# Phase A reshuffle: inner-head sums bank, deferred return of sums to token layout, and the per-step job tables

A Trainium2 kernel in Tile, reviewed for correctness before it was run.

## The reference

~~~python
import numpy as np
import jax
import jax.numpy as jnp
def _softmax(x, axis=-1):
    return jax.nn.softmax(x, axis=axis)
def _gelu(x):
    return jax.nn.gelu(x, approximate=True)
def _silu(x):
    return jax.nn.silu(x)
def _sigmoid(x):
    return jax.nn.sigmoid(x)
def _layernorm(x, axis=-1, eps=1e-05):
    m = jnp.mean(x, axis=axis, keepdims=True)
    v = jnp.var(x, axis=axis, keepdims=True)
    return (x - m) / jnp.sqrt(v + eps)
def _scatter_add(tgt, idx, src, axis=0):
    return tgt.at[idx].add(src)
def _segment_sum(src, seg, n):
    return jax.ops.segment_sum(src, seg, n)
kernel_name = 'mk_seq_postln_d1_jaxref_r4_43dfb8'
def setup_inputs(seed: int=0):
    np.random.seed(seed)
    _w = jnp.asarray
    def _L0_attn_setup():
        import jax, jax.numpy as jnp
        import numpy as np
        B, S, D = (4, 512, 256)
        H, C = (16, 64)
        HID = H * C
        key = jax.random.key(seed)
        ks = jax.random.split(key, 9)
        scale = 0.02
        return {'x': jax.random.normal(ks[0], (B, S, D), dtype=jnp.float32), 'Wq': jax.random.normal(ks[1], (D, HID), dtype=jnp.float32) * scale, 'bq': jnp.zeros((HID,), dtype=jnp.float32), 'Wk': jax.random.normal(ks[2], (D, HID), dtype=jnp.float32) * scale, 'bk': jnp.zeros((HID,), dtype=jnp.float32), 'Wv': jax.random.normal(ks[3], (D, HID), dtype=jnp.float32) * scale, 'bv': jnp.zeros((HID,), dtype=jnp.float32), 'Wo': jax.random.normal(ks[4], (HID, D), dtype=jnp.float32) * scale, 'bo': jnp.zeros((D,), dtype=jnp.float32)}
    _L0_attn_in = _L0_attn_setup()
    def _L0_ffn_setup():
        import jax, jax.numpy as jnp
        import numpy as np
        D = 256
        H = 4
        HD = D // H
        E = 8
        FF = 1024
        CAP_FACTOR = 1.0
        def _ln(x, g, b, eps=1e-05):
            mu = jnp.mean(x, -1, keepdims=True)
            v = jnp.mean((x - mu) ** 2, -1, keepdims=True)
            return (x - mu) * jax.lax.rsqrt(v + eps) * g + b
        def _mha(x, w, b, ow, ob):
            L, N, _ = x.shape
            qkv = x @ w.T + b
            q, k, v = jnp.split(qkv, 3, axis=-1)
            rh = lambda t: t.reshape(L, N, H, HD).transpose(1, 2, 0, 3)
            q, k, v = (rh(q), rh(k), rh(v))
            scores = jnp.einsum('nhld,nhmd->nhlm', q, k) / np.float32(np.sqrt(HD))
            attn = jax.nn.softmax(scores, axis=-1)
            o = jnp.einsum('nhlm,nhmd->nhld', attn, v).transpose(2, 0, 1, 3).reshape(L, N, D)
            return o @ ow.T + ob
        def _moe(x, wg, w1, b1, w2, b2):
            L, N, _ = x.shape
            S = L * N
            cap = int(CAP_FACTOR * S) // E
            xf = x.reshape(S, D)
            gates = jax.nn.softmax(xf @ wg, axis=-1)
            idx = jnp.argmax(gates, axis=-1)
            mask1 = jax.nn.one_hot(idx, E, dtype=x.dtype)
            loc = jnp.sum((jnp.cumsum(mask1, 0) - 1.0) * mask1, -1).astype(jnp.int32)
            keep = loc < cap
            gate_val = jnp.take_along_axis(gates, idx[:, None], -1)[:, 0]
            slot = jnp.where(keep, idx.astype(jnp.int32) * cap + loc, E * cap)
            disp = jnp.zeros((E * cap, D), x.dtype).at[slot].set(xf, mode='drop')
            disp = disp.reshape(E, cap, D)
            h = jnp.einsum('ecd,edf->ecf', disp, w1) + b1[:, None, :]
            y = (jnp.einsum('ecf,efd->ecd', h, w2) + b2[:, None, :]).reshape(E * cap, D)
            out = jnp.where(keep[:, None], gate_val[:, None] * y[jnp.minimum(slot, E * cap - 1)], 0.0)
            return out.reshape(L, N, D)
        key = jax.random.key(seed)
        ks = jax.random.split(key, 8)
        L, N = (256, 16)
        s = 0.02
        return {'x': jax.random.normal(ks[0], (L, N, D), jnp.float32), 'in_proj_w': jax.random.normal(ks[1], (3 * D, D), jnp.float32) * s, 'in_proj_b': jnp.zeros((3 * D,), jnp.float32), 'out_proj_w': jax.random.normal(ks[2], (D, D), jnp.float32) * s, 'out_proj_b': jnp.zeros((D,), jnp.float32), 'ln1_g': jnp.ones((D,), jnp.float32), 'ln1_b': jnp.zeros((D,), jnp.float32), 'ln2_g': jnp.ones((D,), jnp.float32), 'ln2_b': jnp.zeros((D,), jnp.float32), 'wg': jax.random.normal(ks[3], (D, E), jnp.float32) * s, 'w1': jax.random.normal(ks[4], (E, D, FF), jnp.float32) * s, 'b1': jnp.zeros((E, FF), jnp.float32), 'w2': jax.random.normal(ks[5], (E, FF, D), jnp.float32) * s, 'b2': jnp.zeros((E, D), jnp.float32)}
    _L0_ffn_in = _L0_ffn_setup()
    _d = {'L0_attn_x': _L0_attn_in['x'], 'L0_attn_Wq': _L0_attn_in['Wq'], 'L0_attn_bq': _L0_attn_in['bq'], 'L0_attn_Wk': _L0_attn_in['Wk'], 'L0_attn_bk': _L0_attn_in['bk'], 'L0_attn_Wv': _L0_attn_in['Wv'], 'L0_attn_bv': _L0_attn_in['bv'], 'L0_attn_Wo': _L0_attn_in['Wo'], 'L0_attn_bo': _L0_attn_in['bo'], 'L0_ffn_in_proj_w': _L0_ffn_in['in_proj_w'], 'L0_ffn_in_proj_b': _L0_ffn_in['in_proj_b'], 'L0_ffn_out_proj_w': _L0_ffn_in['out_proj_w'], 'L0_ffn_out_proj_b': _L0_ffn_in['out_proj_b'], 'L0_ffn_ln1_g': _L0_ffn_in['ln1_g'], 'L0_ffn_ln1_b': _L0_ffn_in['ln1_b'], 'L0_ffn_ln2_g': _L0_ffn_in['ln2_g'], 'L0_ffn_ln2_b': _L0_ffn_in['ln2_b'], 'L0_ffn_wg': _L0_ffn_in['wg'], 'L0_ffn_w1': _L0_ffn_in['w1'], 'L0_ffn_b1': _L0_ffn_in['b1'], 'L0_ffn_w2': _L0_ffn_in['w2'], 'L0_ffn_b2': _L0_ffn_in['b2']}
    _x0 = _d['L0_attn_x']
    _d['L0_attn_x'] = jax.random.normal(jax.random.fold_in(jax.random.key(seed), 1), (8, 1024, 256), dtype=_x0.dtype)
    del _x0
    return _d
def reference(L0_attn_x, L0_attn_Wq, L0_attn_bq, L0_attn_Wk, L0_attn_bk, L0_attn_Wv, L0_attn_bv, L0_attn_Wo, L0_attn_bo, L0_ffn_in_proj_w, L0_ffn_in_proj_b, L0_ffn_out_proj_w, L0_ffn_out_proj_b, L0_ffn_ln1_g, L0_ffn_ln1_b, L0_ffn_ln2_g, L0_ffn_ln2_b, L0_ffn_wg, L0_ffn_w1, L0_ffn_b1, L0_ffn_w2, L0_ffn_b2):
    def _L0_attn_ref(x, Wq, bq, Wk, bk, Wv, bv, Wo, bo):
        import jax, jax.numpy as jnp
        import numpy as np
        B, S, D = (4, 512, 256)
        H, C = (16, 64)
        HID = H * C
        b, s, _ = x.shape
        inv_sqrt_c = jnp.asarray(1.0 / C ** 0.5, dtype=x.dtype)
        Q = (x @ Wq + bq).reshape(b, s, H, C) * inv_sqrt_c
        K = (x @ Wk + bk).reshape(b, s, H, C)
        V = (x @ Wv + bv).reshape(b, s, H, C)
        scores = jnp.einsum('bshq,bshk->bshqk', Q, K)
        mask = jnp.triu(jnp.ones((C, C), dtype=bool), 1)
        scores = jnp.where(mask, jnp.asarray(-jnp.inf, scores.dtype), scores)
        w = jax.nn.softmax(scores, axis=-1)
        attn = jnp.einsum('bshqk,bshk->bshq', w, V)
        attn = attn.reshape(b, s, HID)
        return attn @ Wo + bo
    def _L0_ffn_ref(x, in_proj_w, in_proj_b, out_proj_w, out_proj_b, ln1_g, ln1_b, ln2_g, ln2_b, wg, w1, b1, w2, b2):
        import jax, jax.numpy as jnp
        import numpy as np
        D = 256
        H = 4
        HD = D // H
        E = 8
        FF = 1024
        CAP_FACTOR = 1.0
        def _ln(x, g, b, eps=1e-05):
            mu = jnp.mean(x, -1, keepdims=True)
            v = jnp.mean((x - mu) ** 2, -1, keepdims=True)
            return (x - mu) * jax.lax.rsqrt(v + eps) * g + b
        def _mha(x, w, b, ow, ob):
            L, N, _ = x.shape
            qkv = x @ w.T + b
            q, k, v = jnp.split(qkv, 3, axis=-1)
            rh = lambda t: t.reshape(L, N, H, HD).transpose(1, 2, 0, 3)
            q, k, v = (rh(q), rh(k), rh(v))
            scores = jnp.einsum('nhld,nhmd->nhlm', q, k) / np.float32(np.sqrt(HD))
            attn = jax.nn.softmax(scores, axis=-1)
            o = jnp.einsum('nhlm,nhmd->nhld', attn, v).transpose(2, 0, 1, 3).reshape(L, N, D)
            return o @ ow.T + ob
        def _moe(x, wg, w1, b1, w2, b2):
            L, N, _ = x.shape
            S = L * N
            cap = int(CAP_FACTOR * S) // E
            xf = x.reshape(S, D)
            gates = jax.nn.softmax(xf @ wg, axis=-1)
            idx = jnp.argmax(gates, axis=-1)
            mask1 = jax.nn.one_hot(idx, E, dtype=x.dtype)
            loc = jnp.sum((jnp.cumsum(mask1, 0) - 1.0) * mask1, -1).astype(jnp.int32)
            keep = loc < cap
            gate_val = jnp.take_along_axis(gates, idx[:, None], -1)[:, 0]
            slot = jnp.where(keep, idx.astype(jnp.int32) * cap + loc, E * cap)
            disp = jnp.zeros((E * cap, D), x.dtype).at[slot].set(xf, mode='drop')
            disp = disp.reshape(E, cap, D)
            h = jnp.einsum('ecd,edf->ecf', disp, w1) + b1[:, None, :]
            y = (jnp.einsum('ecf,efd->ecd', h, w2) + b2[:, None, :]).reshape(E * cap, D)
            out = jnp.where(keep[:, None], gate_val[:, None] * y[jnp.minimum(slot, E * cap - 1)], 0.0)
            return out.reshape(L, N, D)
        y1 = _ln(x + _mha(x, in_proj_w, in_proj_b, out_proj_w, out_proj_b), ln1_g, ln1_b)
        y2 = _ln(y1 + _moe(y1, wg, w1, b1, w2, b2), ln2_g, ln2_b)
        return y2
    x = L0_attn_x
    x = _layernorm(x + _L0_attn_ref(x, L0_attn_Wq, L0_attn_bq, L0_attn_Wk, L0_attn_bk, L0_attn_Wv, L0_attn_bv, L0_attn_Wo, L0_attn_bo), axis=-1)
    x = _layernorm(x + _L0_ffn_ref(x, L0_ffn_in_proj_w, L0_ffn_in_proj_b, L0_ffn_out_proj_w, L0_ffn_out_proj_b, L0_ffn_ln1_g, L0_ffn_ln1_b, L0_ffn_ln2_g, L0_ffn_ln2_b, L0_ffn_wg, L0_ffn_w1, L0_ffn_b1, L0_ffn_w2, L0_ffn_b2), axis=-1)
    return x
_drawn_inputs = setup_inputs
def setup_inputs(seed=0):
    import zlib
    import numpy as np
    out = dict(_drawn_inputs(seed))
    spreads = {'L0_attn_bq': (0.0, 0.8),
     'L0_attn_bk': (0.0, 0.8),
     'L0_attn_bv': (0.0, 0.461),
     'L0_attn_bo': (0.0, 0.1),
     'L0_ffn_in_proj_b': (0.0, 0.48),
     'L0_ffn_out_proj_b': (0.0, 0.1),
     'L0_ffn_ln1_g': (1.0, 0.2),
     'L0_ffn_ln1_b': (0.0, 0.1),
     'L0_ffn_ln2_g': (1.0, 0.2),
     'L0_ffn_ln2_b': (0.0, 0.1),
     'L0_ffn_b1': (0.0, 0.8),
     'L0_ffn_b2': (0.0, 0.8)}
    factors = {'L0_attn_Wq': 8.0,
     'L0_attn_Wk': 8.0,
     'L0_ffn_in_proj_w': 2.893,
     'L0_ffn_wg': 2.727,
     'L0_ffn_w1': 2.956,
     'L0_ffn_w2': 2.824}
    for name, (base, spread) in spreads.items():
        noise = np.random.default_rng([zlib.crc32(name.encode()), seed]).standard_normal(out[name].shape)
        drawn = base * np.exp(spread * noise) if base else spread * noise
        out[name] = jnp.asarray(drawn.astype(out[name].dtype))
    for name, factor in factors.items():
        out[name] = (out[name] * factor).astype(out[name].dtype)
    return out
~~~

## The kernel before

This version passed the check below.

Parts that the change does not touch are left out, as marked.

~~~python
from contextlib import ExitStack
import concourse.bass as bass
import concourse.tile as tile
from concourse import mybir
from concourse.masks import make_identity, make_upper_triangular
from concourse._compat import with_exitstack
FP = mybir.dt.float32
BF = mybir.dt.bfloat16
I32 = mybir.dt.int32
ET = mybir.EngineType
AF = mybir.ActivationFunctionType
ALU = mybir.AluOpType
AX = mybir.AxisListType
PSUM = bass.MemoryType.PSUM
P = 128
D = 256
DC = D // P
H1, C1 = 16, 64
HID = H1 * C1
L, N = 8, 1024
NT = L * N // P
NJ = N // P
E, FF = 8, 1024
FC = FF // P
CAP = L * N // E
PB = P // L
HW2 = 64
RW = 2 * D + 1
EARLY = 2
EPS = 1e-5
MASKED = 1e30
@with_exitstack
def fused_kernel(ctx: ExitStack, tc: tile.TileContext, a: dict, out: bass.AP):
    nc = tc.nc
    const = ctx.enter_context(tc.tile_pool(name="const", bufs=1))
    small = ctx.enter_context(tc.tile_pool(name="small", bufs=4))
    ident = const.tile([P, P], FP, name="ident")
    make_identity(nc, ident)
    mhalf = const.tile([P, 1], FP, name="mhalf")
    nc.gpsimd.memset(mhalf, -0.5)
    dram = ctx.enter_context(tc.tile_pool(name="dram", bufs=1, space=bass.MemoryType.DRAM))
    x1_d = dram.tile([L * N, D], FP, name="x1_d")
    lg_d = dram.tile([NJ, P, L, E], FP, name="lg_d")
    rows_d = dram.tile([L * N, RW], FP, name="rows_d")
    def norm_scalars(r, rs=None):
        st = small.tile([P, 6], FP, name="st")
        nc.vector.bn_stats(out=st, in_=r)
        mv = small.tile([P, 2], FP, name="mv")
        nc.vector.bn_aggr(out=mv, in_=st)
        ve = small.tile([P, 1], FP, name="ve")
        nc.gpsimd.tensor_scalar(ve, mv[:, 1:2], EPS, None, ALU.add)
        if rs is None:
            rs = small.tile([P, 1], FP, name="rs")
        nc.gpsimd.tensor_tensor(rs, ve, mhalf, ALU.pow)
        return mv[:, 0:1], rs
    both = ctx.enter_context(tc.tile_pool(name="both", bufs=1))
    share = {
        "wk": both.tile([P, DC, HID], FP, name="wk"),
        "wq": both.tile([P, DC, HID], FP, name="wq"),
        "wv": both.tile([P, DC, HID], FP, name="wv"),
        "bias": both.tile([P, 2, HID + 4 * E], FP, name="bias"),
        "V": both.tile([P, 2, H1, 4, 32], FP, name="V0"),
        "R": both.tile([P, 4, 8, C1], FP, name="R0"),
        "bqk": both.tile([P, 4], FP, name="bqk"),
        "in_b_v": both.tile([P, D + E], FP, name="row_in_b_v"),
        "wg": both.tile([P, DC, E], FP, name="wg"),
        "ww": both.tile([P, DC, 3, E], FP, name="ww"),
        "wrow": both.tile([P, 2, E], FP, name="wrow"),
        "mean": both.tile([P, E], FP, name="mean"),
        **{n: both.tile([P, DC], FP, name=f"col_{n}") for n in ("ln1_g", "ln1_b", "out_b")},
        "rep": both.tile([P, L, PB], BF, name="rep"),
        "other": both.tile([P, L, PB], BF, name="other"),
# ... lines 73 to 85 left out
    V = matrix(share["V"], "j h u c")
# ... lines 87 to 92 left out
    late = ctx.enter_context(tc.tile_pool(name="late", bufs=1))
    keep = {
        "w12": late.tile([P, DC, E, D], FP, name="w12"),
        "acc": late.tile([P, E, D], FP, name="acc"),
        "hot": late.tile([P, E, NT], FP, name="hot"),
        "gain": late.tile([P, D], FP, name="gain"),
        "red": late.tile([P, NT], FP, name="red"),
# ... lines 100 to 104 left out
def constants(nc, late, keep):
    def new(name, shape):
        keep[name] = late.tile(shape, FP, name=name)
# ... lines 108 to 117 left out
    carry = new("carry", [P, E, NT])
    nc.gpsimd.memset(carry, 1.0)
    nc.gpsimd.memset(carry[:, :, 0:1], 0.0)
    count("first", [P, E], [[CAP, E]], 0, 0)
    count("place", [P, NT], [[P, NT]], 0, 1)
    count("column", [P, P], [[1, P]], 0, 0)
    nc.gpsimd.memset(new("quarter", [P, 1]), 0.25 * EPS)
def phase_a(tc, a, ident, x1_d, norm_scalars, share, view):
    nc = tc.nc
    G = 4
    NR = 4
# ... lines 129 to 152 left out
    with (
        tc.tile_pool(name="aw", bufs=1) as wp,
        tc.tile_pool(name="ax", bufs=2) as xp,
        tc.tile_pool(name="aone", bufs=1) as op,
        tc.tile_pool(name="atok", bufs=2) as tp,
        tc.tile_pool(name="apair", bufs=3, space=PSUM) as pq,
        tc.tile_pool(name="aps", bufs=1, space=PSUM) as pps,
        tc.manual_schedule(),
    ):
# ... lines 162 to 164 left out
        def load(t):
            xT = xp.tile([P, DC, P], FP, name="xT")
# ... lines 167 to 174 left out
        for i, n in enumerate(("k", "q")):
            bias[n] = share["bias"][:, i, :HID]
            nc.scalar.dma_start(bias[n], a[f"b{n}"].partition_broadcast(P))
        nc.vector.tensor_scalar(bias["q"], bias["q"], C1**-0.5, None, ALU.mult)
        bv = wp.tile([P, HID // P], FP, name="bv")
        bv_c = a["bv"].rearrange("(c p) -> p c", p=P)
        for to, of, n in ((0, 0, 2), (2, 5, 3), (5, 2, 3)):
            nc.scalar.dma_start(bv[:, to : to + n], bv_c[:, of : of + n], allow_slow_non_contiguous=True)
        wo = wp.tile([P, HID // P, D], FP, name="wo")
        nc.sync.dma_start(wo, a["Wo"].rearrange("(c p) d -> p c d", p=P))
        bo = wp.tile([P, D], FP, name="bo")
        nc.scalar.dma_start(bo, a["bo"].partition_broadcast(P))
        spare = [[wp.tile([P, 2, 512], FP, name=f"e{i}{j}") for j in range(2)] for i in range(3)]
        sel = wp.tile([P, 4, 32], BF, name="sel")
        late = wp.tile([P, 32], BF, name="late")
        tri = spare[0][0][:, 0, 0:P]
        nc.gpsimd.memset(tri, -MASKED)
        nc.gpsimd.affine_select(
            out=tri, in_=tri, pattern=[[-1, P]], compare_op=ALU.is_gt, fill=0.0, base=0, channel_multiplier=1
        )
# ... lines 195 to 198 left out
        HH = HID // 2
        lim = {}
        for n, big in (("hi", 3e38), ("lo", -3e38)):
            lim[n] = wp.tile([P, HH], BF, name=f"lim_{n}")
            nc.vector.memset(lim[n], big)
            nc.vector.memset(lim[n].rearrange("p (h c) -> p h c", c=C1)[:, :, 0:1], -big)
        odd = wp.tile([P, 1], FP, name="odd")
        nc.vector.tensor_reduce(odd, ident.rearrange("p (t s) -> p s t", s=2)[:, 1, :], AX.X, ALU.add)
        minus = wp.tile([P, 4], FP, name="minus")
# ... lines 208 to 211 left out
        NV = 2 * H1 - TC // C1
        Rs, Ls, Vs = [], [], []
        for i in range(2):
            Ls.append(wp.tile([P, 16, 4, 32], FP, name=f"L{i}"))
            R = wp.tile([P, 4, 8, C1], FP, name=f"R{i}") if i else share["R"]
            nc.gpsimd.memset(R, 0.0)
            Rs.append(R)
            V = wp.tile([P, NV, 4, 32], FP, name=f"V{i}") if i else share["V"].rearrange("p j h u c -> p (j h) u c")[:, :NV]
            nc.gpsimd.memset(V, 0.0)
            for aa in range(4):
                nc.gpsimd.memset(V[32 * aa : 32 * aa + 32, :, :, 8 * aa + 4 : 8 * aa + 5], 1.0)
            Vs.append(V)
        def preset(i):
            nc.vector.tensor_copy(Ls[i], minus[:, None, :, None].to_broadcast([P, 16, 4, 32]))
        preset(0)
        event = wp.tile([1, 1], FP, name="event")
        wait = mybir.DependencyInfo(mybir.DependencyClass.Sync, mybir.DependencyReason.DATA)
        nd = wp.tile([P, 2, HID], FP, name="nd")
        Ss = [wp.tile([P, 4, 2 * G, C1], FP, name=f"S{i}") for i in range(2)]
        nc.gpsimd.memset(Ss[0][:, :, 2 * G - 2 :, 0:32], 0.0)
        nc.gpsimd.memset(Ss[1][:, :, :3, 0:32], 0.0)
        part = {w: wp.tile([P, 2, TC // 2], FP, name=f"part{w}") for w in (16, 8, 4, 2, 1)}
        corner = share["V"].rearrange("p j h u c -> p (j h u c)")[:, NV * P :].rearrange("p (s f) -> p s f", s=2)
        part[0] = corner
        state = {}
        def proj_k(t, half):
            if half == 0:
                state["k", t] = xp.tile([P, HID], FP, name="k")
            k = state["k", t]
            cols = slice(half * 512, half * 512 + 512)
            ps = pps.tile([P, 512], FP, name="ps")
# ... lines 243 to 245 left out
        def proj_v(t, half):
            if half == 0:
                state["vT", t] = op.tile([P, HID // P, P], FP, name="vT")
            vT = state["vT", t]
            ps = pps.tile([P, 512], FP, name="ps")
# ... lines 251 to 266 left out
        def spread_v(t, ww, half):
            src = state["vT", t].rearrange("p i (w u a b) -> p i w u a b", w=2, u=4, a=4)
            for qd in (2 * half, 2 * half + 1):
                r, at, n = qd // 2, H1 * (qd % 2), 8 - qd % 2 * (2 + qd // 2)
                V = Vs[ww][:, at + r : at + r + 2 * n - 1 : 2].rearrange("p i u (a b) -> p i u a b", a=4)
                for aa in range(4):
                    nc.vector.tensor_copy(
                        V[32 * aa : 32 * aa + 32, :, :, aa, 0:4],
                        src[32 * qd : 32 * qd + 32, :n, ww, :, aa, :],
                    )
        def proj_q(t, half):
            qm = state["qm", t]
            cols = slice(half * 512, half * 512 + 512)
            ps = pps.tile([P, 512], FP, name="ps")
            for c in range(DC):
                nc.tensor.matmul(ps, xT_of[t][:, c, :], w["q"][:, c, cols], start=c == 0, stop=c == DC - 1)
            nc.vector.scalar_tensor_tensor(
                qm[:, 0, cols], ps, C1**-0.5, bias["q"][:, cols], ALU.mult, ALU.add
            )
        def extrema(t, half):
            if half == 0:
                state["qm", t] = xp.tile([P, 2, HID], FP, name="qm")
# ... lines 289 to 292 left out
            lo = op.tile([P, HH], FP, name="lo")
            state["scan", t, half] = nc.vector.tensor_tensor_scan(lo, lim["lo"], k[:, cols], 0.0, ALU.max, ALU.min)
            state["lo", t, half] = lo
        def products(t, half):
            qm = state["qm", t]
            cols = slice(half * HH, half * HH + HH)
            hi, lo = qm[:, 1, cols], state["lo", t, half]
            nc.gpsimd.tensor_tensor(hi, hi, qm[:, 0, cols], ALU.mult)
            nc.gpsimd.tensor_tensor(lo, lo, qm[:, 0, cols], ALU.mult)
        def maxima(t, half):
            hi, lo = state["qm", t][:, 1, half * HH : half * HH + HH], state["lo", t, half]
            nc.vector.tensor_tensor(hi, hi, lo, ALU.max)
        def build(t, r):
            ww, g = divmod(r, 2)
            cols = slice(g * 512, g * 512 + 512)
            tok = slice(64 * ww, 64 * ww + 64)
            R = Rs[r % 2].rearrange("(x b s) c h i -> x b s c (h i)", b=4, s=2)
            q = state["qm", t][tok].rearrange("(x b) s f -> x b s f", b=4)
            moved = []
            for b in range(4):
                for s in range(2):
                    moved.append((None, nc.gpsimd.dma_start(R[:, b, s, b, :], q[:, b, s, cols])))
            Lt = Ls[r % 2].rearrange("(u a b s) g c j -> u a b s g c j", u=4, a=4, b=4)
            k = state["k", t][tok].rearrange("(u a b) (g j) -> u a b g j", u=4, a=4, j=32)
            for u in range(4):
                for aa in range(4):
                    queue = nc.scalar if t + r == 0 and aa % 2 else nc.sync
                    one = queue.dma_start(
                        Lt[u, aa, :, 0, :, aa, :], k[u, aa, :, 16 * g : 16 * g + 16, :]
# ... lines 322 to 324 left out
        def gather(r):
            one = nc.gpsimd.memset(event, 0.0)
            for _, dma in state["moved"]:
                tc.add_manual_dep(one.ins, dma.ins.name, wait, reason="operands")
            state["ready", r % 2] = one, state["moved"]
        def scores(t, c, which):
            r = c // 2
            R, Lt = Rs[r % 2], Ls[r % 2]
            h0 = (c % 2) * G
            pair = [pq.tile([P, 2, 512], FP, name="pair") for _ in range(2)]
            bank = [pair[u // 2][:, u % 2, :] for u in range(4)]
            work = plan[c % 4][which]
            n = max(w[2] for w in work)
            starts, at = {}, 0
            for h, jb, m, mask in work:
                starts[h] = at
                at += 4 * m
            fill = [starts[w[0]] for w in work if w[3]]
            masked = [w[0] for w in work if w[3]]
            a0, a1 = fill[0], fill[-1] + 4 * n
            for h, jb, m, mask in sorted(work, key=lambda w: w[3]):
# ... lines 346 to 356 left out
                for u in range(4):
                    pr = slice(32 * u, 32 * u + 32)
                    one = nc.tensor.matmul(
                        bank[u][:, starts[h] : starts[h] + 4 * m].rearrange("p (b i) -> p b i", i=m),
                        Lt[pr, 2 * (h0 + h) + jb].rearrange("p a j -> p (a j)"),
                        R[pr, :, h0 + h, 64 - m :],
                        start=not mask,
                        stop=not mask or h == masked[-1],
# ... lines 365 to 367 left out
                    tc.add_manual_dep(one.ins, ready.ins.name, wait, reason="operands")
# ... lines 369 to 372 left out
            for i in range(2):
                nc.scalar.activation(es[i][:, :, :at], pair[i][:, :, :at], AF.Exp)
            state["e", t, c, which] = es, starts
        def sums(t, c, which):
            ww, g = divmod(c, 4)
            h0 = g * G
            ps = pps.tile([P, 512], FP, name="sum")
            alone = which == "inner"
            heads = inner[g] if alone else (2 * which, 2 * which + 1)
            groups = (2,) if alone else (which, 2)
            spans, at = [], 0
            for h in heads:
                hp = h0 + h
                v = 2 * slot[hp // 2] + hp % 2
                todo = [(k, w) for k in groups for w in plan[g][k] if w[0] == h]
                width = max(w[2] for _, w in todo)
                dst = ps[:, at : at + 4 * width].rearrange("p (b i) -> p b i", b=4)
                spans.append((at, width))
                at += 4 * width
                for x, (k, (_, jb, n, _)) in enumerate(todo):
                    e, starts = state["e", t, c, k]
                    for u in range(4):
                        nc.tensor.matmul(
                            dst[32 * u : 32 * u + 32, :, width - n :],
                            Vs[ww][:, H1 * jb + v, u, :],
                            e[u // 2][:, u % 2, starts[h] : starts[h] + 4 * n].rearrange("p (b i) -> p b i", b=4),
                            start=x == 0,
                            stop=x == len(todo) - 1,
                            skip_group_check=True,
                        )
            last = alone or which == 1 and g not in inner
            if not alone:
                spare.append(state.pop(("e", t, c, which))[0])
            if last:
                spare.append(state.pop(("e", t, c, 2))[0])
            S = Ss[g // 2]
            to = G * (g % 2) + heads[0]
            pieces = [(0, 2)] if spans[0][1] == spans[1][1] else [(0, 1), (1, 1)]
            for x, nh in pieces:
                start, width = spans[x]
                nc.scalar.copy(
                    S[:, :, to + x : to + x + nh, C1 - width :].rearrange("p b h i -> p h b i"),
                    ps[:, start : start + 4 * nh * width].rearrange("p (h b i) -> p h b i", h=nh, b=4),
                )
            if alone and c == 6 and t + 1 < NT:
                token_v_more(t + 1, ps, 2 * P)
            if last and g % 2 == 1:
                tok = nd[64 * ww : 64 * ww + 64].rearrange("(x b) s f -> x b s f", b=4)
                Sx = S.rearrange("(x b) c h i -> x b c (h i)", b=8)
                for b in range(4):
                    for s in range(2):
                        nc.gpsimd.dma_start(
                            tok[:, b, s, (h0 - G) * C1 : (h0 + G) * C1], Sx[:, 4 if s else b, b, :]
                        )
        def token_v(t, ps):
            for i in range(2):
                nc.tensor.transpose(ps[:, (2 + i) * P : (3 + i) * P], state["vT", t][:, HID // P - 2 + i, :], ident)
            state["vt", t] = op.tile([P, TC], FP, name="vt")
            state["pv", t] = ps
        def token_v_more(t, ps, at):
            for x, (ch, r) in enumerate(((2, slice(96, 128)), (5, slice(0, 32)))):
                nc.tensor.matmul(
                    ps[:, at + 32 * x : at + 32 * x + 32],
                    state["vT", t][:, slot[ch], :],
                    ident[:, r],
                    start=True,
                    stop=True,
                )
            for x in range(2):
                nc.scalar.copy(
                    state["vt", t][:, (TC - 32) * x : (TC - 32) * x + 32], ps[:, at + 32 * x : at + 32 * x + 32]
                )
        def token_v_out(t):
            nc.scalar.copy(state["vt", t][:, 32 : TC - 32], state["pv", t][:, 2 * P :])
        def token_row(row, level, second):
            w, b, nb = level
# ... lines 449 to 451 left out
        def token_tiles(t, n):
            tiles = []
            flat, at = None, 0
            for w, b, nb in levels[n]:
                if w > 1:
                    if flat is None:
                        size = sum(x * x * y for x, _, y in levels[n] if x > 1)
                        flat = (tp if n != "F" else op).tile([P, size], FP, name="s" if n != "F" else "s4")
                    s = flat[:, at : at + nb * w * w].rearrange("p (b i j) -> p b i j", b=nb, i=w)
                    at += nb * w * w
                else:
                    s = part[w][:, 1, :]
                    s = s[:, :, None] if w else s
                tiles.append(s)
            state["s", t, n] = flat, tiles
        def token_scores(t, n):
            token_tiles(t, n)
            for level, s in zip(levels[n], state["s", t, n][1]):
# ... lines 470 to 475 left out
        def token_less(t, n):
            for level, s in zip(levels[n], state["s", t, n][1]):
                w = level[0]
                m = token_row(state["qm", t][:, 1, own], level, 1)
                if w > 1:
                    m = m[:, :, :, None].to_broadcast([P, level[2], w, w])
                one = nc.gpsimd.tensor_tensor(s, s, m, ALU.subtract)
                if n == "A" and t + 1 < NT:
                    tc.add_manual_dep(one.ins, state["scan", t + 1, 0].ins.name, wait, reason="behind the scans")
        def token_exp(t, n):
            flat, tiles = state["s", t, n]
            nc.scalar.activation(flat, flat, AF.Exp)
            for level, s in zip(levels[n], tiles):
                if level[0] < 2:
                    nc.scalar.activation(s, s, AF.Exp)
        def token_weigh(t, n):
            for level, s in zip(levels[n], state["s", t, n][1]):
                w, b, nb = level
                v = token_row(state["vt", t], level, 0)
                if w < 2:
                    num = part[w][:, 0, :]
                    nc.vector.tensor_tensor(num[:, :, None] if w else num, s, v, ALU.mult)
                    continue
                nc.vector.tensor_reduce(token_place(level, 1), s, AX.X, ALU.add)
                nc.vector.tensor_tensor(s, s, v[:, :, None, :].to_broadcast([P, nb, w, w]), ALU.mult)
        def token_place(level, z):
            w, b, nb = level
            return part[w][:, z, :].rearrange("p (b i) -> p b i", i=w)[:, b : b + nb, :]
        def token_sums(t, n):
            for level, s in zip(levels[n], state["s", t, n][1]):
                if level[0] > 1:
                    nc.vector.tensor_reduce(token_place(level, 0), s, AX.X, ALU.add)
        columns = (slice(0, T0), own, slice(T0 + TC, HID))
        def invert(t, n):
            if n == 0:
                state["att", t] = op.tile([P, HID], FP, name="att")
            att = state["att", t]
            cols = columns[n]
            if n == 1:
                both = nd[:, :, own]
                nc.vector.tensor_tensor(both, both, corner, ALU.add)
                for w, p in part.items():
# ... lines 518 to 520 left out
                    nc.vector.tensor_tensor(rows, rows, p.rearrange("p s (b i) -> p s b i", i=w), ALU.add)
            nc.vector.reciprocal(att[:, cols], nd[:, 1, cols])
        def divide(t, n):
            att, cols = state["att", t], columns[n]
            nc.vector.tensor_tensor(att[:, cols], att[:, cols], nd[:, 0, cols], ALU.mult)
        def store(t):
            nc.sync.dma_start(x1_d[t * P : (t + 1) * P, :], state["x1o", t])
        def turn(t):
            state["attT", t] = op.tile([P, HID // P, P], FP, name="attT")
            ps = pq.tile([P, 2, 512], FP, name="pair").rearrange("p a (c t) -> p (a c) t", t=P)
# ... lines 531 to 533 left out
        def residual(t):
            xr = op.tile([P, D], FP, name="xr")
            nc.sync.dma_start(xr, x_d[:, t, :])
            state["xr", t] = xr
        def residual_bias(t):
            xr = state["xr", t]
            nc.gpsimd.tensor_tensor(xr, xr, bo, ALU.add)
        def output_v(t):
            ps = pps.tile([P, 512], FP, name="ps")
# ... lines 543 to 552 left out
        def output(t, half):
# ... lines 554 to 558 left out
            if half == 1:
                r = op.tile([P, D], FP, name="r")
                nc.vector.tensor_tensor(r, ps[:, :D], state["xr", t], ALU.add)
                state["r", t] = r, norm_scalars(r)
        def normal(t):
            r, (mean, rs) = state["r", t]
            o = op.tile([P, D], FP, name="x1o")
# ... lines 566 to 568 left out
        def lead_load(n):
            if n == 0:
# ... lines 571 to 578 left out
                nc.sync.dma_start(share["in_b_v"][:, :D], a["in_b_v"].partition_broadcast(P))
            else:
                nc.sync.dma_start(view["x"][n - 1], x1_v[n - 1])
        def lead_mask():
# ... lines 583 to 591 left out
        def lead_logits():
            def column(n):
                return share[n][:, :, None].to_broadcast([P, DC, E])
            ww, wg, mean, wrow = (share[n] for n in ("ww", "wg", "mean", "wrow"))
            ones = share["wk"][:, 0, HID - P :]
            nc.vector.memset(ones, 1.0)
            w = ww[:, :, 0, :]
            nc.vector.tensor_tensor(w, wg, column("ln1_g"), ALU.mult)
            ps = pq.tile([P, 2, 512], FP, name="pair")
# ... lines 601 to 604 left out
            nc.vector.tensor_copy(view["wi"][:, :, 3 * D :], w)
            nc.vector.tensor_tensor(ww[:, :, 1, :], w, column("out_b"), ALU.mult)
            nc.vector.tensor_tensor(ww[:, :, 2, :], wg, column("ln1_b"), ALU.mult)
            for c in range(DC):
                nc.tensor.matmul(
                    ps[:, 1, : 2 * E],
                    ones,
                    ww[:, c, 1:, :].rearrange("p k e -> p (k e)"),
                    start=c == 0,
                    stop=c == DC - 1,
# ... lines 615 to 617 left out
        def lead_turn(k):
            ps = pq.tile([P, 2, 512], FP, name="pair")
# ... lines 620 to 625 left out
            for i in range(4):
                (nc.scalar.copy if i % 2 else nc.vector.tensor_copy)(
                    view["xT"][:, :, :, 4 * k + i, :],
                    ps[:, i // 2, (i % 2) * D : (i % 2 + 1) * D].rearrange("p (c b n) -> p c b n", c=DC, n=PB),
                )
        def lead_qk(c, which):
            xT = view["xT"].rearrange("p c b l n -> p c (b l n)")
            ch = which * DC + c
            ps = pq.tile([P, 2, 512], FP, name="pair")
# ... lines 635 to 643 left out
            nc.scalar.activation(
# ... lines 645 to 647 left out
                bias=share["bqk"][:, ch : ch + 1],
                scale=1.0 if which else HW2**-0.5,
            )
        def lead_v(k):
            xT = view["xT"].rearrange("p c b l n -> p c b (l n)")
            ps = pq.tile([P, 2, 512], FP, name="pair")
# ... lines 654 to 688 left out
        }
        head = {
            1: [("", token_less, "A"), ("", token_less, "B")],
            5: [("", token_less, "C")],
        }
        fill_a = {
            0: [("", spread_v, 1, 0), ("", spread_v, 1, 1)],
            2: [("-", residual)],
            3: [("", token_less, "F"), ("+", products, 0)],
            4: [("+", maxima, 0)],
            5: [("+", products, 1), ("-", residual_bias)],
            6: [("--", normal), ("+", maxima, 1)],
            7: [("", token_sums, "C")],
        }
        middle = {
            1: [("", token_exp, "A")],
# ... lines 705 to 707 left out
        }
        fill_b = {
            0: [("+", extrema, 0)],
            1: [("-", invert, 2), ("-", token_sums, "F"), ("-", invert, 1), ("-", divide, 1)],
            2: [("", token_scores, "F"), ("", token_weigh, "A"), ("", token_weigh, "B")],
            3: [("", token_sums, "A"), ("", token_sums, "B"), ("", token_scores, "C"), ("-", divide, 2)],
            4: [("-", turn), ("+", extrema, 1)],
            5: [("", token_weigh, "F"), ("+", spread_v, 0, 0), ("+", spread_v, 0, 1)],
            6: [("", token_weigh, "C")],
            7: [("+", token_scores, "A"), ("", invert, 0), ("+", token_scores, "B"), ("", divide, 0)],
        }
        def side(t, job):
            if job is None:
# ... lines 721 to 725 left out
        proj_k(0, 0)
        extrema(0, 0)
        proj_q(0, 0)
        products(0, 0)
        maxima(0, 0)
        build(0, 0)
        gather(0)
# ... lines 733 to 735 left out
        proj_v(0, 1)
        spread_v(0, 0, 0)
        spread_v(0, 0, 1)
        token_v(0, pps.tile([P, 512], FP, name="ps"))
        token_v_more(0, state["pv", 0], 0)
        token_v_out(0)
        preset(1)
        extrema(0, 1)
        products(0, 1)
        maxima(0, 1)
        token_scores(0, "A")
        token_scores(0, "B")
        before = None
        for t in range(NT + 1):
            live, more = t < NT, t + 1 < NT
            for c in range(8):
                mixed = c % 4 in inner
                first = inner[c % 4][0] == 0 if mixed else 0
                for job in head.get(c, ()):
                    side(t, job)
                if live:
                    scores(t, c, 2)
                if c % 2 == 1 and (live and c < 7 or more):
                    gather((c + 1) // 2 % 4)
                if live and c % 2 == 0 and c < 6:
                    build(t, c // 2 + 1)
                elif c == 6 and more:
                    build(t + 1, 0)
                if before is not None:
                    sums(*before)
                    before = None
                if c == 6 and t + 2 < NT:
                    load(t + 2)
                if c == 7 and t > 1:
                    store(t - 2)
                for job in fill_a.get(c, ()):
# ... lines 772 to 779 left out
                if live:
                    if c % 4 > 1:
                        sums(t, c - 1, "inner")
                    if not mixed:
                        scores(t, c, 1)
                        sums(t, c, 0)
                    before = (t, c, int(first) if mixed else 1)
                for job in fill_b.get(c, ()):
                    side(t, job)
# ... lines 789 to 792 left out
def phase_b(tc, a, ident, x1_d, rows_d, lg_d, keep, norm_scalars, share, view):
    nc = tc.nc
    HW = 64
    B = P // L
    NB = P // B
    with (
        tc.tile_pool(name="bw", bufs=1) as wp,
        tc.tile_pool(name="bgroup", bufs=2) as gp,
        tc.tile_pool(name="bx", bufs=1) as xp,
        tc.tile_pool(name="bwork", bufs=2) as kp,
        tc.tile_pool(name="bsc", bufs=2, space=PSUM) as p2,
        tc.tile_pool(name="bps", bufs=1, space=PSUM) as p1,
        tc.tile_pool(name="bfill", bufs=3, space=PSUM) as pf,
        tc.manual_schedule(),
    ):
        wi, bqk, rep, other = view["wi"], share["bqk"], share["rep"], share["other"]
        ww, wrow = share["ww"], share["wrow"]
        rows = {"in_b_v": share["in_b_v"]}
        for n in ("out_b", "ln1_g", "ln1_b", "ln2_b"):
            rows[n] = wp.tile([P, D + E], FP, name=f"row_{n}")
            nc.scalar.dma_start(rows[n][:, :D], a[n].partition_broadcast(P))
        wout = wp.tile([P, DC, D + E], FP, name="wout")
        nc.sync.dma_start(wout[:, :, :D], a["out_wT"].rearrange("(c p) f -> p c f", p=P))
        outw = wp.tile([P, DC, D], FP, name="outw")
        nc.sync.dma_start(outw, a["out_w"].rearrange("(c p) f -> p c f", p=P))
        b1 = wp.tile([P, FC, E], FP, name="b1")
        nc.sync.dma_start(b1, a["b1T"].rearrange("(c p) e -> p c e", p=P))
        w12, acc = keep["w12"], keep["acc"]
        nc.gpsimd.memset(acc, 0.0)
        nc.sync.dma_start(acc[0:1].rearrange("p e d -> p (e d)"), a["b2"].rearrange("(o e) d -> o (e d)", o=1))
        G = {("x", 0): view["x"][0], ("x", 1): view["x"][1], ("qk", 0): view["qk"], ("v", 0): view["v"]}
# ... lines 824 to 827 left out
        def beside():
            ps = pf.tile([P, 512], FP, name="fill")
            for k in range(DC):
                for c in range(DC):
                    nc.tensor.matmul(
                        ps[:, k * E : (k + 1) * E],
                        outw[:, c, k * P : (k + 1) * P],
                        ww[:, c, 0, :],
                        start=c == 0,
                        stop=c == DC - 1,
                    )
            nc.vector.tensor_copy(wout[:, :, D:], ps[:, : DC * E].rearrange("p (k e) -> p k e", k=DC))
        def load_x(j):
            G["x", j] = view["x"][j % 3] if j % 3 < 2 else xp.tile([P, L, D], FP, name="x")
            nc.sync.dma_start(G["x", j], x1_v[j])
        def turn_x(j, l0):
            if l0 == 0:
                G["xT", j] = view["xT"]
                G["qk", j] = xp.tile([P, DC, 2, N], FP, name="qk") if j % 2 else view["qk"]
            ps = pf.tile([P, 512], FP, name="fill")
# ... lines 848 to 858 left out
        def project_qk(j, c, which, half):
# ... lines 860 to 862 left out
            ps = pf.tile([P, 512], FP, name="fill")
# ... lines 864 to 867 left out
            nc.scalar.activation(
# ... lines 869 to 871 left out
                bias=bqk[:, ch : ch + 1],
                scale=1.0 if which else HW**-0.5,
            )
        def project_v(j, b):
            xT = G["xT", j].rearrange("p c b l n -> p c b (l n)")
            if b == 0:
                G["v", j] = xp.tile([P, NB, D + E], FP, name="v") if j % 2 else view["v"]
            ps = pf.tile([P, 512], FP, name="fill")
# ... lines 880 to 886 left out
        def move_logits(j):
# ... lines 888 to 892 left out
            G["lg", j] = xp.tile([P, L, E], FP, name="lg", bufs=2)
            nc.sync.dma_start(G["lg", j], lg_d[j])
        def scores(j, c, ib):
            qk = G["qk", j]
            sc = p2.tile([P, 2, 512], FP, name="sc")
# ... lines 898 to 918 left out
            mx = kp.tile([P, 8], FP, name="mx")
            nc.vector.tensor_reduce(mx, sc.rearrange("p h (b k) -> p (h b) k", b=4), AX.X, ALU.max)
            nc.vector.tensor_scalar(mx, mx, -1.0, None, ALU.mult)
            s = kp.tile([P, 8, P], FP, name="s")
            sm = kp.tile([P, 8], FP, name="sm")
# ... lines 924 to 938 left out
        def turn_s(state):
# ... lines 940 to 942 left out
            sT = kp.tile([P, 8, P], FP, name="sT")
            nc.scalar.copy(sT, pt)
            return sT
        def weighted(j, c, ib, sT):
            if c == 0 and ib == 0:
                G["oT", j] = gp.tile([P, DC, L, P], FP, name="oT")
            ps = pf.tile([P, 512], FP, name="fill")
# ... lines 950 to 964 left out
        def residual(j, l0):
            xb = kp.tile([P, 2, D], FP, name="xb")
            nc.gpsimd.tensor_tensor(
                xb, G["x", j][:, l0 : l0 + 2, :], rows["out_b"][:, None, :D].to_broadcast([P, 2, D]), ALU.add
            )
            G["xb", j, l0] = xb
        def output(j, l):
            if l == 0:
                G["rs", j] = gp.tile([P, L], FP, name="rs")
            if l % 2 == 0:
                G["r", j, l] = kp.tile([P, 2, D], FP, name="r"), G["xb", j, l], []
            r, xb, scalars = G["r", j, l - l % 2]
            r, xb = r[:, l % 2, :], xb[:, l % 2, :]
            ps = pf.tile([P, 512], FP, name="fill")
# ... lines 979 to 986 left out
        def normal(j, l0):
            r, _, sc = G["r", j, l0]
            yx = kp.tile([P, 2, 2 * D], FP, name="yx")
            y = yx[:, :, :D]
            for l in range(2):
# ... lines 992 to 997 left out
                )
            nc.gpsimd.tensor_tensor(
                yx[:, :, D:],
                G["x", j][:, l0 : l0 + 2, :],
# ... lines 1002 to 1007 left out
        def exps(j):
# ... lines 1009 to 1011 left out
            top = kp.tile([P, L], FP, name="top")
# ... lines 1013 to 1015 left out
        def choice(j):
            lg = G["lg", j]
            total = kp.tile([P, L], FP, name="total")
# ... lines 1019 to 1021 left out
            gate = kp.tile([P, L, 1], FP, name="gate")
# ... lines 1023 to 1029 left out
        def load_expert(e, piece, w1=True):
            f0 = piece * 2 * P
            G["we", e, piece] = []
            for n in ("w1", "w2") if w1 else ("w2",):
                w = kp.tile([P, 2, D], FP, name=n)
# ... lines 1035 to 1037 left out
        def expert(e, piece):
            w1, w2 = G["we", e, piece]
            if piece == 0:
                G["pw", e] = p1.tile([P, 512], FP, name="pw")
# ... lines 1042 to 1065 left out
        def fills(j):
            o = [[], [], [], []]
            nxt, prv = j + 1, j - 1
            N = nxt < NJ
            O = prv >= 0
            X = 0 <= j < E - EARLY
# ... lines 1072 to 1166 left out
def phase_c(tc, a, ident, rows_d, keep, out, view):
    nc = tc.nc
    ST = CAP // P
    Q = 4
    NQ = NT // Q
    with (
        tc.tile_pool(name="cone", bufs=1) as op,
        tc.tile_pool(name="cwork", bufs=4) as kp,
        tc.tile_pool(name="crow", bufs=6) as gp,
        tc.tile_pool(name="cnorm", bufs=3) as np_,
        tc.tile_pool(name="cp", bufs=3, space=PSUM) as pp,
        tc.tile_pool(name="cw", bufs=1, space=PSUM) as pw,
        tc.tile_pool(name="cq", bufs=4, space=PSUM) as pq,
        tc.manual_schedule(),
    ):
        hot, red, first, place = keep["hot"], keep["red"], keep["first"], keep["place"]
        flat = hot.rearrange("p e t -> p (e t)")
        def new(name, shape=(P, NT)):
            return op.tile(list(shape), FP, name=name)
# ... lines 1186 to 1189 left out
        def load(e, halves=(0, 1), behind=None):
            if 0 in halves:
                ex[e] = view["experts"][e % 3]
            for h in halves:
                fs = slice(h * FC // 2, (h + 1) * FC // 2)
                for w, n in zip(ex[e], ("w1T", "w2")):
                    one = nc.sync.dma_start(w[:, fs, :], a[n][e].rearrange("(c p) d -> p c d", p=P)[:, fs, :])
                    if behind is not None:
                        tc.add_manual_dep(one.ins, behind.ins.name, wait, reason="transfers in turn with the rows")
# ... lines 1199 to 1203 left out
        def expert(e, fc):
            w1, w2 = ex[e]
            if fc == 0:
                ex["w", e] = pw.tile([P, DC * D], FP, name="pw")
# ... lines 1208 to 1226 left out
        p_in = pp.tile([P, 512], FP, name="ps")
        nc.tensor.matmul(p_in, keep["before"], flat, start=True, stop=True)
        p_tot = pp.tile([P, 512], FP, name="ps")
# ... lines 1230 to 1243 left out
        p_over = pp.tile([P, 512], FP, name="ps")
# ... lines 1245 to 1269 left out
        ALL = [P, NT, E]
# ... lines 1271 to 1292 left out
        K, KD = 8, 2
        p_tok = pq.tile([P, 512], FP, name="pr")
        column = keep["column"]
        for k in range(NT // K):
            ts = slice(K * k, K * k + K)
            is_low = np_.tile([P, K, P], BF, name="is_low")
# ... lines 1299 to 1304 left out
            is_high = np_.tile([P, K, NT], BF, name="is_high")
# ... lines 1306 to 1311 left out
            both = np_.tile([P, K, 2, NT], BF, name="both")
# ... lines 1313 to 1332 left out
        token = op.tile([P, NT], I32, name="token")
# ... lines 1334 to 1340 left out
        gap = op.tile([1, 1], FP, name="gap")
        def gather(q, i):
            if i == 0:
                st["g", q] = gp.tile([P, Q, RW], FP, name="g")
# ... lines 1345 to 1351 left out
        def turned(q, pair):
            g = st["g", q]
            pt = pp.tile([P, 512], FP, name="ps")
# ... lines 1355 to 1360 left out
            xT = kp.tile([P, 4, P], FP, name="xT")
# ... lines 1362 to 1364 left out
        def product(q, pair):
            e = Q * q // ST
            xT = st["xT", q, pair]
            pr = pq.tile([P, 512], FP, name="pr")
# ... lines 1369 to 1387 left out
        def spread(q, k, i, row):
            turn = q + 1 + k
            if turn not in moments:
                moments[turn] = kp.tile([P, 2, Q, 2], FP, name="mv"), set()
            moments[turn][1].add(k)
            s6 = kp.tile([P, 6], FP, name="s6")
            nc.vector.bn_stats(out=s6, in_=row)
            nc.vector.bn_aggr(out=moments[turn][0][:, k, i, :], in_=s6)
        def blend(q, pair):
            g, pr = st["g", q], st["pr", q, pair]
            if pair == 0:
                st["gate", q] = kp.tile([P, Q], FP, name="gate")
                tt(st["gate", q], g[:, :, 2 * D], valid[:, Q * q : Q * q + Q], ALU.mult)
                st["z", q] = np_.tile([P, Q, D], FP, name="z")
# ... lines 1402 to 1412 left out
        def roots(turn):
            if turn in moments:
                mv, ks = moments[turn]
                mv = mv[:, min(ks) : max(ks) + 1]
                h = kp.tile([P, 2, Q], FP, name="h")[:, : len(ks)]
                nc.scalar.activation(h, mv[:, :, :, 1], AF.Sqrt, bias=keep["quarter"], scale=0.25)
                st["h", turn] = mv, h, min(ks)
        def scales(turn):
            if turn in moments:
                mv, h, k0 = st["h", turn]
                n = mv.shape[1]
                ve = kp.tile([P, 2, Q], FP, name="ve")[:, :n]
                rs = kp.tile([P, 2, Q], FP, name="rs")[:, :n]
                nm = kp.tile([P, 2, Q], FP, name="nm")[:, :n]
# ... lines 1427 to 1433 left out
        def normed(k, q):
            src, dst = st["zn"[k], q], np_.tile([P, Q, D], FP, name="no"[k])
# ... lines 1436 to 1492 left out
def kernel(**inputs):
# ... lines 1494 to 1522 left out
    aps = {
        n[len("in_") :]: nc.dram_tensor(n, w.shape, mybir.dt.from_np(w.dtype), kind="ExternalInput").ap()
        for n, w in arrays.items()
    }
    out = nc.dram_tensor("out", (L * N, D), FP, kind="ExternalOutput").ap()
# ... lines 1528 to 1532 left out
~~~

## The change

The change evens out engine load across the eight steps of phase A. The small matmuls of `token_v_more` now issue directly behind the head sums in the same PSUM bank, and their evacuation becomes `token_v_more_out`, so TensorE does not wait for the copies to `S`. The DMAs that carry `S` back into `nd` become `bring_back`, which for step 1 is issued a step later so that the gpsimd queue does not stall. Several token-path jobs (`token_less`, `token_weigh`, `token_sums`, `maxima`, `invert`) move to steps where their engine has room.

~~~diff
--- before.py
+++ after.py
@@ -404,8 +404,11 @@
             if not alone:
                 spare.append(state.pop(("e", t, c, which))[0])
             if last:
                 spare.append(state.pop(("e", t, c, 2))[0])
+            also = alone and c == 6 and t + 1 < NT
+            if also:
+                token_v_more(t + 1, ps, 2 * P)
             S = Ss[g // 2]
             to = G * (g % 2) + heads[0]
             pieces = [(0, 2)] if spans[0][1] == spans[1][1] else [(0, 1), (1, 1)]
             for x, nh in pieces:
@@ -413,18 +416,24 @@
                 nc.scalar.copy(
                     S[:, :, to + x : to + x + nh, C1 - width :].rearrange("p b h i -> p h b i"),
                     ps[:, start : start + 4 * nh * width].rearrange("p (h b i) -> p h b i", h=nh, b=4),
                 )
-            if alone and c == 6 and t + 1 < NT:
-                token_v_more(t + 1, ps, 2 * P)
+            if also:
+                token_v_more_out(t + 1, ps, 2 * P)
             if last and g % 2 == 1:
-                tok = nd[64 * ww : 64 * ww + 64].rearrange("(x b) s f -> x b s f", b=4)
-                Sx = S.rearrange("(x b) c h i -> x b c (h i)", b=8)
-                for b in range(4):
-                    for s in range(2):
-                        nc.gpsimd.dma_start(
-                            tok[:, b, s, (h0 - G) * C1 : (h0 + G) * C1], Sx[:, 4 if s else b, b, :]
-                        )
+                state["back"] = ww, g
+                if c != 1:
+                    bring_back(t)
+        def bring_back(t):
+            ww, g = state["back"]
+            S, h0 = Ss[g // 2], g * G
+            tok = nd[64 * ww : 64 * ww + 64].rearrange("(x b) s f -> x b s f", b=4)
+            Sx = S.rearrange("(x b) c h i -> x b c (h i)", b=8)
+            for b in range(4):
+                for s in range(2):
+                    nc.gpsimd.dma_start(
+                        tok[:, b, s, (h0 - G) * C1 : (h0 + G) * C1], Sx[:, 4 if s else b, b, :]
+                    )
         def token_v(t, ps):
             for i in range(2):
                 nc.tensor.transpose(ps[:, (2 + i) * P : (3 + i) * P], state["vT", t][:, HID // P - 2 + i, :], ident)
             state["vt", t] = op.tile([P, TC], FP, name="vt")
@@ -437,8 +446,9 @@
                     ident[:, r],
                     start=True,
                     stop=True,
                 )
+        def token_v_more_out(t, ps, at):
             for x in range(2):
                 nc.scalar.copy(
                     state["vt", t][:, (TC - 32) * x : (TC - 32) * x + 32], ps[:, at + 32 * x : at + 32 * x + 32]
                 )
@@ -688,18 +698,16 @@
             4: ("+", proj_v, 0), 5: ("+", proj_v, 1), 6: ("all", output_v), 7: ("all", output_o),
         }
         head = {
             1: [("", token_less, "A"), ("", token_less, "B")],
-            5: [("", token_less, "C")],
         }
         fill_a = {
             0: [("", spread_v, 1, 0), ("", spread_v, 1, 1)],
+            1: [("-", invert, 2), ("-", token_sums, "F")],
             2: [("-", residual)],
-            3: [("", token_less, "F"), ("+", products, 0)],
-            4: [("+", maxima, 0)],
-            5: [("+", products, 1), ("-", residual_bias)],
+            3: [("", bring_back), ("+", products, 0)],
+            5: [("", token_less, "C"), ("+", products, 1), ("-", residual_bias)],
             6: [("--", normal), ("+", maxima, 1)],
-            7: [("", token_sums, "C")],
         }
         middle = {
             1: [("", token_exp, "A")],
             2: [("", token_exp, "B")],
@@ -707,15 +715,15 @@
             6: [("", token_exp, "C")],
         }
         fill_b = {
             0: [("+", extrema, 0)],
-            1: [("-", invert, 2), ("-", token_sums, "F"), ("-", invert, 1), ("-", divide, 1)],
-            2: [("", token_scores, "F"), ("", token_weigh, "A"), ("", token_weigh, "B")],
+            1: [("-", invert, 1), ("-", divide, 1)],
+            2: [("", token_scores, "F"), ("", token_less, "F"), ("", token_weigh, "A"), ("", token_weigh, "B")],
             3: [("", token_sums, "A"), ("", token_sums, "B"), ("", token_scores, "C"), ("-", divide, 2)],
-            4: [("-", turn), ("+", extrema, 1)],
-            5: [("", token_weigh, "F"), ("+", spread_v, 0, 0), ("+", spread_v, 0, 1)],
+            4: [("-", turn), ("+", maxima, 0), ("+", extrema, 1), ("", token_weigh, "F")],
+            5: [("+", spread_v, 0, 0), ("+", spread_v, 0, 1)],
             6: [("", token_weigh, "C")],
-            7: [("+", token_scores, "A"), ("", invert, 0), ("+", token_scores, "B"), ("", divide, 0)],
+            7: [("", token_sums, "C"), ("+", token_scores, "A"), ("", invert, 0), ("+", token_scores, "B"), ("", divide, 0)],
         }
         def side(t, job):
             if job is None:
                 return
@@ -737,8 +745,9 @@
         spread_v(0, 0, 0)
         spread_v(0, 0, 1)
         token_v(0, pps.tile([P, 512], FP, name="ps"))
         token_v_more(0, state["pv", 0], 0)
+        token_v_more_out(0, state["pv", 0], 0)
         token_v_out(0)
         preset(1)
         extrema(0, 1)
         products(0, 1)
~~~

## The check

The check is the build for the chip, then a run in the instruction-level simulator with its race detector on. The run must end, and the outputs must be finite and agree with the reference within bounds. The ways it can end:

A. it passes
B. a data race: two accesses to the same memory (SBUF, PSUM or DRAM) that nothing orders, a PSUM bank conflict among them
C. a semaphore race: a wait that different increments can meet, or an increment or clear that is not ordered with a wait and can change what the wait sees
D. deadlock or hang: instructions wait on each other for ever, whether the build finds the cycle, the simulator stops, or the run times out
E. NaN or inf turns up in an output or on the way
F. wrong values: finite, but they differ from the reference by more than the check allows
G. a read of memory that was never written or still holds another tile's data, or an access out of bounds
H. the build refuses the kernel: no space, an operand or instruction that the hardware rules do not allow, or a check of the builder such as low-precision accumulation
I. the chip stops the program with an error

## The review, before the run

Only program order within phase A changes. The question is whether a reader now precedes its writer, or a slot is reused before its last reader.

**`sum` bank, `token_v_more` before the copies.** These matmuls used to follow the copies to `S`; now they precede them, so any column overlap would destroy sums.
- The call needs `alone and c == 6`, so g = 2 and the heads are `inner[2]`.
- The token window is T0 = 352, TC = 320. This follows from `slice(32, TC - 32)` being 256 wide and from channels 2 and 5 supplying 32 columns each.
- Heads 8 and 9 therefore keep only the off-diagonal block, width 32. The memset `Ss[1][:, :, :3, 0:32]` agrees.
- Two spans of 4·32 fill columns 0–255. The new matmuls write 256–319, so they are disjoint.
- `start=True` clears written-bits, not data (the Trainium skill, PSUM page), and no accumulation into that bank follows.
- Tile orders same-bank accesses, so the copies wait for these matmuls.
- Both visible call sites have a matching `token_v_more_out`.

**`state["back"]` and `bring_back`.**
- For c = 1 the inner sums run late in step 2 and store (0, 1).
- In step 3, `sums(*before)` is `sums(t, 2, 1)`. With g = 2 it does not touch the entry, and it writes `Ss[1]`.
- `fill_a[3]` then reads `Ss[0]`, columns 0–511.
- `Ss[0]` is next written by `sums(t, 4, 0)` in step 4, after the DMAs.
- c = 3, 5 and 7 still bring back at once, including c = 7 in step 0 of the next trip and of the drain trip.
- The sequence of gpsimd DMAs (build, bring, build) is unchanged, eight each.

**`nd`.**
- The step-3 DMAs overwrite partitions 0–63, columns 0–511.
- Their last readers for t−1 are `divide(0)` in step 7 and `invert(1)`/`divide(1)` in step 1.
- `divide(2)` in `fill_b[3]` reads columns from 672, which are overwritten only in step 4.
- `invert(2)` in `fill_a[1]` follows the step-0 DMAs.

**Single-slot tiles.**
- `lo`: `maxima(t+1, 0)` precedes `extrema(t+1, 1)` in the `fill_b[4]` list. `build(t+1, 0)` reads the result in step 6.
- `s4`: `token_sums` F runs in step 1, before `token_scores` F in step 2.
- `att`: unchanged. Created in step 7, last read by `turn` in step 4.
- `vt`: the F reader moves earlier and the C reader stays in step 6, so reuse is no tighter.

**Tag `s`, two slots.** C takes A's slot after `token_sums` A in step 3. `token_sums` C now opens `fill_b[7]`, ahead of `token_scores` for the next A and B. No slot wait points forward.

**`part`.** `invert(t-1, 1)` reads all parts in `fill_b[1]`, after F's sums. The next writers (`token_scores` F, `token_weigh` A) start in `fill_b[2]`. `token_sums` C in step 7 still precedes the next `invert(1)`.

**Deadlock.** Every dependence checked points backward in program order, including those through the gpsimd queue. `bring_back` waits for scalar copies whose sums rest on earlier `gather` events.

**Drain trip.** Jobs marked "" should be skipped at t = NT, as the old `token_less` entries needed. The "-" jobs moved only within step 1.

**Least trusted place.** `token_weigh` F moves from `fill_b[5]` to `fill_b[4]`, while `token_exp` F sits in the one `middle` entry not shown, with a key between 2 and 6.
- Keys 3 and 4 are safe: `middle` precedes `fill_b` in a step, since C has its exp and its weigh both in step 6. `token_less` F now comes in `fill_b[2]`.
- Key 5 would weigh raw scores and give wrong values.
- The old spacing (less in step 3, weigh in step 5) and C's pattern (less 5, exp 6) point to 4.

**Numerics.** No arithmetic, dtype or shape changes.

Chances: A 0.89, B 0.02, C 0.01, D 0.02, E 0.005, F 0.035, G 0.01, H 0.01, I 0.

Forecast: A.

## The result

The version passed the check. It also gave the right result on a Trainium2 chip.

## Why

No version with a part left out was run, so the reasons come from the code and the passing result. The slips named below were not run.

**The shared `sum` bank.** Before the change, the copies to `S` came ahead of `token_v_more`, so an overlap of columns would have done no harm. Now `token_v_more(t + 1, ps, 2 * P)` comes first, and only the layout keeps the sums.
- The two inner heads of g = 2 take 4·32 columns each, which is 0–255. The new matmuls write 256–287 and 288–319.
- With `start=True` they clear written-bits and not data, as the Trainium skill's PSUM page states. Every head-sum matmul of that call is already issued, so nothing accumulates there afterwards.
- Had one head been 64 wide, the spans would have reached past column 255 and the sums would have been overwritten with finite, wrong values.
- Had the call stood inside a `todo` loop of more than one entry, a later matmul of the open group could have overwritten its partial sum instead of adding.

**The split of `token_v_more`.** It now only computes; `token_v_more_out` writes columns 0–31 and 288–319 of `vt`. Both call sites have the pair: in `sums` under `also`, and in the prologue with offset 0. Without the second half, `token_weigh` would read columns of `vt` that this trip never wrote.

**`bring_back`.** `state["back"]` is a single cell, and the deferred call must find what step 2 stored.
- `sums(t, 1, "inner")` in step 2 stores (0, 1). In step 3, `sums(*before)` is for c = 2, where `g % 2 == 1` is false, so the cell stays.
- `fill_a[3]` then reads `Ss[0]`. The next writer of `Ss[0]` is `sums(t, 4, 0)` in step 4.
- Deferred to `fill_a[4]` or to step 5, the call would have found g = 3 in the cell, because the c = 3 sums replace it in step 4 ahead of `fill_a`. Columns 0–511 for that token half would not have been written.
- In `nd`, `invert` and `divide` of the own columns of t−1 end in `fill_b[1]`. `divide(2)` in `fill_b[3]` reads only columns from 672.

**The single slot of `lo`.** `fill_b[4]` lists `maxima` 0 ahead of `extrema` 1. In the reverse order, the scan of `extrema` (waiter, earlier in code) would need the slot still held for the reads in `maxima` (holder, later in code). Both are on the vector queue under `tc.manual_schedule()`, so that would be a deadlock.

**The two slots of tag `s`.** With the slots taken in turn, A, B and C of one trip have slots 0, 1 and 0. The next A takes B's slot, free since step 3, and the next B takes C's. `token_sums` C now stands first in `fill_b[7]`, ahead of both `token_scores`, so the release comes before the request. Placed behind `token_scores` B, it would again have made a wait on something later in code.

**Token group F.** Scores and subtraction now stand in that order in `fill_b[2]`, the weighing in `fill_b[4]`, and the sums in `fill_a[1]` of the next trip, ahead of `invert` 1. The step that holds `token_exp` F is in the part of `middle` left out. Correct values in the simulator and on the chip make it very unlikely that the exponential falls after the weighing.

**Not settled.** The widths in `plan` and `levels` are inferred from visible slices and memsets. No timing is shown, so whether the change gains anything is open.

## On a chip

A simulator pass leaves open what the chip does with its own PSUM written-bits and with two engines in one bank, which the Trainium skill's PSUM page says can go wrong on silicon, sometimes with no error raised. Here the stated Trainium2 run gave the right result, so that run showed no such fault in this version; how many runs were made is not stated.

## The review in hindsight

The forecast was right. The deciding step was to list, for each moved job, the last reader and the next writer of its buffer, and to find every dependence pointing backward in code. The bank arithmetic ("Two spans of 4·32 fill columns 0–255") closed the one place where the change replaced ordering by layout.

The place it trusted least, `token_weigh` F, hung on a `middle` key in the left-out lines. It gave the keys that would be safe and the one that would not, and argued for 4 from spacing; the pass fits 3 or 4 and does not tell them apart.

One omission is real but harmless. "The sequence of gpsimd DMAs (build, bring, build) is unchanged" is true of DMAs only. The memset of `gather(2)` at the head of step 3 used to follow the c = 1 DMAs and now precedes `bring_back` in the gpsimd queue. That memset waits for the DMAs of `build(t, 2)`, issued earlier, so no cycle arises. The review covered it only by the general line on the gpsimd queue.

## What to carry to other kernels

When work moves between steps of a hand-ordered schedule, write down for each moved job the last reader and the next writer of every buffer it touches, and check that each wait still points backward in code. Where matmuls move ahead of the copies out of a shared PSUM bank, work out the column ranges, because layout now does what order did before, and check that no accumulation group in that bank is still open on a quadrant that a matmul with `start=True` writes when it is issued. When a call is deferred through one state cell, walk every store to that cell between the save and the use.
